# A change to a kernel

A Trainium2 kernel in raw Bass. Each change is traced through the code before it is run; then its result is given, and at the end why.

## The inputs

The reference program's inputs, by name, type and shape:

~~~text
x: float32 [1, 256, 256, 128]
L0_conv_mask: float32 [1, 256, 256]
L0_conv_ln_w: float32 [128]
L0_conv_ln_b: float32 [128]
L0_conv_w_tri: float32 [128, 4]
L0_conv_w_q: float32 [128, 128]
L0_conv_w_k: float32 [128, 128]
L0_conv_w_v: float32 [128, 128]
L0_conv_w_g: float32 [128, 128]
L0_conv_b_g: float32 [128]
L0_conv_w_o: float32 [128, 128]
L0_conv_b_o: float32 [128]
L1_conv_in_proj_w: float32 [512, 128]
L1_conv_conv_w: float32 [256, 1, 3, 3]
L1_conv_conv_b: float32 [256]
L1_conv_x_proj_w: float32 [4, 40, 256]
L1_conv_dt_projs_w: float32 [4, 256, 8]
L1_conv_dt_projs_b: float32 [4, 256]
L1_conv_A_logs: float32 [1024, 16]
L1_conv_Ds: float32 [1024]
L1_conv_ln_w: float32 [256]
L1_conv_ln_b: float32 [256]
L1_conv_out_proj_w: float32 [128, 256]
~~~

## The kernel

This version passes the check below. Parts that the changes do not touch are left out, as marked.

~~~python
import math
from contextlib import ExitStack
import concourse.bass as bass
from concourse import mybir
P = 128
ALU = mybir.AluOpType
ACT = mybir.ActivationFunctionType
F32 = mybir.dt.float32
BF16 = mybir.dt.bfloat16
def wait(eng, sem, value):
    if not (isinstance(value, int) and value <= 0):
        eng.wait_ge(sem, value)
def turns(n, h, more=0):
    return (n - h) * 8 + 16 * more
def layer0(nc, T, N):
    HD, NH = 32, 4
    NT = N // P
    x_rows = T["x"][0]
    xnT = nc.dram_tensor("l0_xnT", [N // 2, P, 2 * N], F32, kind="Internal").ap()
    trid = nc.dram_tensor("l0_tri", [NH, N, N], F32, kind="Internal").ap()
    maskd = nc.dram_tensor("l0_mask", [3, N, N], BF16, kind="Internal").ap()
    with ExitStack() as ctx:
        def sb(name, shape, dt=F32):
            return ctx.enter_context(nc.sbuf_tensor(name, shape, dt))
# ... lines 25 to 35 left out
        with ExitStack() as c:
            CH, TOK = 2 * N // P, P
            xin = c.enter_context(nc.sbuf_tensor("xin", [P, 2, TOK, P], F32))
            st = c.enter_context(nc.sbuf_tensor("gst", [P, 32, CH, 6], F32))
            mvg = c.enter_context(nc.sbuf_tensor("mvg", [P, 32, 2], F32))
            dev = c.enter_context(nc.sbuf_tensor("dev", [P, 32], F32))
            std = c.enter_context(nc.sbuf_tensor("std", [P, 32], F32))
            ps = c.enter_context(nc.psum_tensor("ps_stat", [P, 2, 512], F32))
            s_x = [c.enter_context(nc.semaphore(f"s_x0{h}")) for h in range(2)]
            s_w = c.enter_context(nc.semaphore("s_w0"))
            s_red = c.enter_context(nc.semaphore("s_red"))
            s_v = c.enter_context(nc.semaphore("s_v0"))
            s_p = c.enter_context(nc.semaphore("s_p0"))
            s_s = c.enter_context(nc.semaphore("s_s0"))
# ... lines 50 to 52 left out
                def _(sp):
                    for k in range(CH):
                        wait(sp, s_red, k - 1)
                        sp.dma_start(xin[:, k % 2].rearrange("p t c -> p (t c)"), xv[:, k]).then_inc(s_x[k % 2], 16)
                        if k == 0:
                            sp.dma_start(ident0[:], T["ident"]).then_inc(s_w, 16)
                            sp.dma_start(lw[:], T["l0_ln_w"].rearrange("(p o) -> p o", o=1)).then_inc(s_w, 16)
                            sp.dma_start(lb[:], T["l0_ln_b"].rearrange("(p o) -> p o", o=1)).then_inc(s_w, 16)
                    sp.wait_ge(s_w, 48)
# ... lines 62 to 87 left out
                def _(pe):
                    pe.wait_ge(s_v, 1)
                    pe.matmul(ps[:, 0, 0:32], mean_w[:], mvg[:, :, 0], start=True, stop=True).then_inc(s_p, 1)
                    pe.wait_ge(s_v, 4)
                    pe.matmul(ps[:, 1, 0:32], mean_w[:], dev[:], start=True, stop=True).then_inc(s_p, 1)
                @block.scalar
                def _(act):
                    act.wait_ge(s_p, 2)
                    nc.scalar.activation(std[:], ps[:, 1, 0:32], ACT.Sqrt, bias=eps0[:]).then_inc(s_s, 1)
        with ExitStack() as c:
            W2 = 2 * NT
            NP = N // 2
            BUFS = 4
            xt = c.enter_context(nc.sbuf_tensor("xt", [P, BUFS, W2, P], F32))
            xh = c.enter_context(nc.sbuf_tensor("xh", [P, BUFS, W2, P], F32))
            bs = c.enter_context(nc.sbuf_tensor("bs", [P, BUFS, W2, 6], F32))
            mv0 = c.enter_context(nc.sbuf_tensor("mv0", [P, BUFS, W2, 2], F32))
            sd = c.enter_context(nc.sbuf_tensor("sd", [P, BUFS, W2], F32))
            xo = c.enter_context(nc.sbuf_tensor("xo", [P, BUFS, W2 * P], F32))
            tr = c.enter_context(nc.sbuf_tensor("tr", [NH, BUFS, W2 * P], F32))
            wtri = c.enter_context(nc.sbuf_tensor("wtri", [P, NH], F32))
            mk = c.enter_context(nc.sbuf_tensor("mk", [P, NT, N], F32))
            mk1 = c.enter_context(nc.sbuf_tensor("mk1", [P, NT, N], F32))
            mb = c.enter_context(nc.sbuf_tensor("mb", [P, 3, NT, N], BF16))
            pt = c.enter_context(nc.psum_tensor("pt", [P, 2, 512], F32))
            pb = c.enter_context(nc.psum_tensor("pb", [NH, 2, 512], F32))
            s_w = c.enter_context(nc.semaphore("s_wB"))
            s_x = [c.enter_context(nc.semaphore(f"s_xB{h}")) for h in range(BUFS)]
            s_gn = c.enter_context(nc.semaphore("s_gn"))
            s_bn = c.enter_context(nc.semaphore("s_bn"))
            s_sd = c.enter_context(nc.semaphore("s_sd"))
            s_rc = c.enter_context(nc.semaphore("s_rc"))
            s_ln = c.enter_context(nc.semaphore("s_lnB"))
            s_t = c.enter_context(nc.semaphore("s_tB"))
            s_xo = c.enter_context(nc.semaphore("s_xo"))
            s_b = c.enter_context(nc.semaphore("s_bB"))
            s_tr = c.enter_context(nc.semaphore("s_tr"))
            s_so = [c.enter_context(nc.semaphore(f"s_so{h}")) for h in range(BUFS)]
            s_st = [c.enter_context(nc.semaphore(f"s_stB{h}")) for h in range(BUFS)]
            s_m = c.enter_context(nc.semaphore("s_mB"))
            s_mo = c.enter_context(nc.semaphore("s_moB"))
# ... lines 129 to 141 left out
            def dmas(n, h, more=0):
                return (n - h) * 16 // BUFS + 16 * more if isinstance(n, int) else (n - h) * (16 // BUFS) + 16 * more
# ... lines 144 to 148 left out
                    def load(n, h):
                        wait(sp, s_gn, n * 2 - 7)
                        src = x_rows[bass.ds(2 * n, 2)] if not isinstance(n, int) else x_rows[2 * n:2 * n + 2]
                        sp.dma_start(xt[:, h], src.rearrange("r (a p) c -> p (r a) c", p=P)).then_inc(s_x[h], 16)
                    def store_xn(n, h):
                        sp.wait_ge(s_xo, n + 1)
                        sp.dma_start(xnT[n] if isinstance(n, int) else xnT[bass.ds(n, 1)].rearrange("o p t -> (o p) t"), xo[:, h]).then_inc(s_so[h], 16)
                    def store_bias(n, h):
                        sp.wait_ge(s_tr, n + 1)
                        dst = trid[:, bass.ds(2 * n, 2), :] if not isinstance(n, int) else trid[:, 2 * n:2 * n + 2, :]
                        sp.dma_start(dst, tr[:, h].rearrange("h (r n) -> h r n", r=2)).then_inc(s_st[h], 16)
                    def turn(t, h, stages):
                        if not (isinstance(t, int) and t + 2 >= NP):
                            load(t + 2, (h + 2) % BUFS)
                        if "mid" in stages:
                            store_xn(t - 1, (h - 1) % BUFS)
                        if "end" in stages:
                            store_bias(t - 2, (h - 2) % BUFS)
# ... lines 167 to 177 left out
                def _(pool):
                    def turn(n, h, stages):
                        if "new" not in stages:
                            return
                        pool.wait_ge(s_x[h], dmas(n, h, 1))
                        wait(pool, s_t, n - 3)
                        nc.gpsimd.tensor_tensor(xh[:, h], xt[:, h], gmx[:].unsqueeze(1).to_broadcast([P, W2, P]), ALU.subtract).then_inc(s_gn, 1)
                        pool.wait_ge(s_gn, n * 2 + 1)
                        nc.gpsimd.tensor_tensor(xh[:, h], xh[:, h], grx[:].unsqueeze(1).to_broadcast([P, W2, P]), ALU.mult).then_inc(s_gn, 1)
                    pairs(pool, turn)
# ... lines 188 to 257 left out
        with ExitStack() as c:
            def sc(name, shape, dt=F32):
                return c.enter_context(nc.sbuf_tensor(name, shape, dt))
            def sem(name):
                return c.enter_context(nc.semaphore(name))
# ... lines 263 to 288 left out
            banks = c.enter_context(nc.psum_tensor("banks", [P, 8, 512], F32))
# ... lines 290 to 311 left out
            def all_rows(eng, turn):
                turn(0, 0, ("new",))
                turn(1, 1, ("new", "mid"))
                for r in (2, 3, 4):
                    turn(r, r % 2, ("new", "mid", "end"))
                with eng.Fori(2, N // 2 - 1) as i:
                    turn(2 * i + 1, 1, ("new", "mid", "end"))
                    turn(2 * i + 2, 0, ("new", "mid", "end"))
                turn(N - 1, 1, ("new", "mid", "end"))
                turn(N, 0, ("mid", "end"))
                turn(N + 1, 1, ("end",))
# ... lines 323 to 335 left out
                    def load_row(r, h):
                        sp.dma_start(xn[:, h], xnT[bass.ds((r - h) // 2, 1), :, h * N:h * N + N].rearrange("o p t -> (o p) t")).then_inc(s_xn[h], 16)
                        for d in range(NH):
                            sp.dma_start(mrow[HD * d:HD * d + 3, h], maskd[:, bass.ds(r, 1), :].rearrange("q o n -> q (o n)")).then_inc(s_mk[h], 16)
# ... lines 340 to 368 left out
                    def turned(r, h):
                        for d in range(NH):
                            pe.wait_ge(s_ex, r * NH + (d + 1))
                            for k in range(NT):
                                for a in range(NT):
                                    mm = pe.transpose(banks[:, 2 + d, (k * NT + a) * P:(k * NT + a + 1) * P],
                                                      ss[:, h, d, a, k * P:(k + 1) * P], ident0[:])
                            mm.then_inc(s_tf, 1)
                    def sums(r, h, d):
                        if d == 0:
                            wait(pe, s_gs, r)
                            pe.wait_ge(s_ve, r * 2 + 1)
                        pe.wait_ge(s_ta if d % 2 else s_tv, r * 2 + (d // 2 + 1))
                        for k in range(NT):
                            mm = pe.matmul(ps_o[HD * d:HD * d + HD, 0:N], vv[:, h, k, HD * d:HD * d + HD], pT[:, d, k],
                                           start=(k == 0), stop=(k == NT - 1))
                        if d == NH - 1:
                            mm.then_inc(s_o, 1)
# ... lines 387 to 397 left out
                    def turn_factors(r):
                        pe.wait_ge(s_dn, r * 2 + 2)
                        wait(pe, s_xe, r - 1)
                        for a in range(NT):
                            mm = pe.transpose(ps_x[:, a * P:(a + 1) * P], den[:, a].rearrange("p h d -> p (h d)"), ident0[:])
                        mm.then_inc(s_gt, 1)
                    def output(r, h):
                        pe.wait_ge(s_gs, r + 1)
                        pe.wait_ge(s_xr[h], turns(r, h, 1))
                        pe.wait_ge(s_fc, min(r + 2, N) if isinstance(r, int) else r + 2)
                        wait(pe, s_xe, r)
                        for a in range(NT):
                            dst = ps_x[:, N + a * P:N + (a + 1) * P]
                            pe.matmul(dst, wo0[:], goT[:, h, a * P:(a + 1) * P], start=True, stop=False)
                            mm = pe.matmul(dst, xr[:, h, a], ident0[:], start=False, stop=True)
                        mm.then_inc(s_xf, 1)
# ... lines 414 to 471 left out
                    def factors(r, h):
                        dve.wait_ge(s_ex, r * NH + NH)
                        dve.wait_ge(s_ge, r + 1)
                        wait(dve, s_gt, r)
                        nc.vector.scalar_tensor_tensor(out=den[:].rearrange("p a h d -> p (a h) d"),
                                                       in0=ge[:, h].rearrange("p a (h d) -> p (a h) d", h=NH), scalar=1.0,
                                                       in1=se[:, h].rearrange("p a h -> p (a h)").unsqueeze(2).to_broadcast([P, NT * NH, HD]),
                                                       op0=ALU.add, op1=ALU.mult).then_inc(s_dn, 1)
                        dve.wait_ge(s_dn, r * 2 + 1)
                        nc.vector.reciprocal(den[:], den[:]).then_inc(s_dn, 1)
                    def gated(r, h):
                        dve.wait_ge(s_o, r + 1)
                        dve.wait_ge(s_fc, r + 1)
                        wait(dve, s_xf, r - 1)
                        nc.vector.tensor_tensor(goT[:, h], ps_o[:, 0:N], fT[:], ALU.mult).then_inc(s_gs, 1)
# ... lines 487 to 516 left out
                    def minus(r, h, d):
                        dve.wait_ge(s_sm, r * NH + (d + 1))
                        nc.vector.tensor_scalar(nmx[:, h, d], mx[:, h, d], -1.0, None, ALU.mult).then_inc(s_nm, 1)
# ... lines 520 to 533 left out
        with ExitStack() as c:
            RN = 8
            NC = N // RN
            xa = c.enter_context(nc.sbuf_tensor("xa", [P, 2, RN, N], F32))
            xb = c.enter_context(nc.sbuf_tensor("xb", [P, 2, RN, N + 2], F32))
            z = c.enter_context(nc.sbuf_tensor("z", [P, N + 2], F32))
            s_i = c.enter_context(nc.semaphore("s_iN"))
            s_x = [c.enter_context(nc.semaphore(f"s_xN{h}")) for h in range(2)]
            s_n = c.enter_context(nc.semaphore("s_nN"))
            s_o = [c.enter_context(nc.semaphore(f"s_oN{h}")) for h in range(2)]
            s_z = c.enter_context(nc.semaphore("s_zN"))
            def chunks(eng, step):
                step(0, 0)
                step(1, 1)
                with eng.Fori(1, NC // 2) as i:
                    step(2 * i, 0)
                    step(2 * i + 1, 1)
            with nc.Block() as block:
                @block.sync
                def _(sp):
                    sp.wait_ge(s_i, 1)
                    for edge in (0, N + 1):
                        sp.dma_start(T["xgp"][:, edge], z[:]).then_inc(s_z, 16)
                    def step(k, h):
                        wait(sp, s_n, k - 1)
                        sp.dma_start(xa[:, h], T["x1T"][:, bass.ds(RN * k, RN), :]).then_inc(s_x[h], 16)
                    chunks(sp, step)
                    sp.wait_ge(s_z, 32)
                @block.scalar
                def _(act):
                    def step(k, h):
                        act.wait_ge(s_n, k + 1)
                        act.dma_start(T["xgp"][:, bass.ds(RN * k + 1, RN), :], xb[:, h]).then_inc(s_o[h], 16)
                    chunks(act, step)
                    for h in range(2):
                        act.wait_ge(s_o[h], 8 * NC)
                @block.vector
                def _(dve):
                    nc.vector.memset(z[:], 0.0)
                    nc.vector.memset(xb[:], 0.0).then_inc(s_i, 1)
                    dve.wait_ge(s_i, 1)
                    def step(k, h):
                        dve.wait_ge(s_x[h], turns(k, h, 1))
                        wait(dve, s_o[h], turns(k, h))
                        nc.vector.tensor_scalar(xb[:, h, :, 1:N + 1], xa[:, h], gm[:], gs[:], ALU.subtract, ALU.mult).then_inc(s_n, 1)
                    chunks(dve, step)
def layer1(nc, T, H, W):
    NB_ROW = W // 32
    NB = (H // 16) * NB_ROW
    KS = (0, 2, 1, 3)
    TABLES = "natural_log_exp_and_others"
    NST = 16
    UN = 4 * NST
    HB = 4
    PLAIN_ODD = (5, 13)
    C_EVEN = ()
    def turned(v):
        return v % 2 == 1 and v % NST not in PLAIN_ODD
    def c_pool(v):
        return v % 2 == 1 or v % NST in C_EVEN
    def turned_of(v):
        return sum(turned(w) for w in range(v))
    def plain_of(v):
        return v - turned_of(v)
    def c_pool_of(v):
        return sum(c_pool(w) for w in range(v))
    def c_dve_of(v):
        return v - c_pool_of(v)
    def before(of, v, b):
        return (b * 4 + v // NST) * of(NST) + of(v % NST)
    NT, NP, NCP, NCD = turned_of(UN), plain_of(UN), c_pool_of(UN), c_dve_of(UN)
    with ExitStack() as ctx:
        def sb(name, shape, dt=F32):
            return ctx.enter_context(nc.sbuf_tensor(name, shape, dt))
        def sem(name):
            return ctx.enter_context(nc.semaphore(name))
        dA = ctx.enter_context(nc.psum_tensor("dA", [P, 2, 512], F32))
        dbx = ctx.enter_context(nc.psum_tensor("dbx", [P, 2, 512], F32))
        yps = ctx.enter_context(nc.psum_tensor("yps", [P, 4, 256], F32))
        cps = ctx.enter_context(nc.psum_tensor("cps", [P, 512], F32))
        misc = ctx.enter_context(nc.psum_tensor("misc", [P, 512], F32))
# ... lines 615 to 667 left out
        bscr = nc.dram_tensor("l1_bscr", [2, 2 * NST, 512], F32, kind="Internal").ap()
        with ExitStack() as c2:
            def sb2(name, shape, dt=F32):
                return c2.enter_context(nc.sbuf_tensor(name, shape, dt))
# ... lines 672 to 681 left out
            s_ld = c2.enter_context(nc.semaphore("s_ld1"))
            s_ld2 = c2.enter_context(nc.semaphore("s_ld2"))
            s_zero = c2.enter_context(nc.semaphore("s_zero1"))
            s_v = c2.enter_context(nc.semaphore("s_v1"))
            s_scaled = c2.enter_context(nc.semaphore("s_scaled"))
            s_tp = c2.enter_context(nc.semaphore("s_tp1"))
            s_cp = c2.enter_context(nc.semaphore("s_cp1"))
            s_a = c2.enter_context(nc.semaphore("s_a1"))
# ... lines 690 to 702 left out
                        (opw, T["out_proj_w"]),
                        (ident[:], T["ident"]),
                        (pfwd[:], T["pfwd"]),
                        (pbwd[:], T["pbwd"].rearrange("o l q -> l o q")),
                        (selF, T["selc"]),
                    ]
                    for dst, src in loads:
                        sp.dma_start(dst, src, allow_slow_non_contiguous=True).then_inc(s_ld, 16)
                    sp.wait_ge(s_zero, 1)
                    for k in range(4):
                        for f in range(2):
                            sp.dma_start(dpw[:, k, f, 96:104], T["dt_projs_w"][k, f * P:(f + 1) * P, :]).then_inc(s_ld2, 16)
                    sp.wait_ge(s_ld, 16 * 14)
                    sp.wait_ge(s_ld2, 16 * 8)
                @block.vector
                def _(dve):
                    nc.vector.memset(dpw, 0.0).then_inc(s_zero, 1)
                    nc.vector.memset(wx[:], 0.0).then_inc(s_v, 1)
                    nc.vector.memset(zeros[:], 0.0)
                    nc.vector.memset(xdbl[:], 0.0)
                    nc.vector.memset(dA[:], 0.0)
                    nc.vector.memset(dAs[:], 0.0)
                    nc.vector.memset(epsc[:], 1e-5)
                    dve.wait_ge(s_ld, 16 * 14)
                    dve.wait_ge(s_v, 1)
                    for f in range(2):
                        for t in range(9):
                            last = nc.vector.tensor_scalar(tmpw[:, f * 9 + t], win[:, f], cw[:, f, t:t + 1], None, ALU.mult)
                    last.then_inc(s_scaled, 1)
                    nc.vector.tensor_copy(selc[:], selF)
                    nc.vector.tensor_scalar(dtc[:], dtb[:], -1.0, 20.0, ALU.mult, ALU.add)
                    nc.vector.tensor_tensor(dsum[:], dsr[:, 0], dsr[:, 1], ALU.add).then_inc(s_v, 1)
                    dve.wait_ge(s_v, 2)
                    nc.vector.tensor_tensor(dsum[:], dsum[:], dsr[:, 2], ALU.add).then_inc(s_v, 1)
                    dve.wait_ge(s_v, 3)
                    nc.vector.tensor_tensor(dsum[:], dsum[:], dsr[:, 3], ALU.add).then_inc(s_v, 1)
                    nc.vector.tensor_scalar(nident[:], ident[0:96, 0:96], -1.0, None, ALU.mult)
                    dve.wait_ge(s_v, 4)
                    for f in range(2):
                        nc.vector.tensor_scalar(dsd[:, f], ident[:], dsum[:, f:f + 1], None, ALU.mult)
                    dve.wait_ge(s_a, 1)
                    nc.vector.tensor_scalar(aneg[:], a4[:], -1.0, None, ALU.mult)
                    wcf = wconv.rearrange("p f t c -> p (f t) c")
                    for n in range(18):
                        dve.wait_ge(s_tp, n + 1)
                        nc.vector.tensor_copy(wcf[:, n], misc[:, 0:P]).then_inc(s_cp, 1)
                    n = 18
                    for f in range(2):
                        dve.wait_ge(s_tp, n + 1)
                        nc.vector.tensor_copy(wz[:, f], misc[:, 0:P]).then_inc(s_cp, 1)
                        n += 1
                    for k in range(4):
                        for f in range(2):
                            dve.wait_ge(s_tp, n + 1)
                            for r in (0, 32, 64):
                                nc.vector.tensor_copy(wx[:, k, f, r:r + NST], misc[:, 8 + NST:8 + 2 * NST])
                            nc.vector.tensor_copy(wx[:, k, f, 16:32], misc[:, 8:8 + NST])
                            nc.vector.tensor_copy(wx[:, k, f, 96:104], misc[:, 0:8]).then_inc(s_cp, 1)
                            n += 1
                    for k in range(4):
                        for f in range(2):
                            dve.wait_ge(s_tp, n + 1)
                            nc.vector.tensor_copy(wdt[:, k, f], misc[0:104, 0:P]).then_inc(s_cp, 1)
                            n += 1
                    for f in range(2):
                        dve.wait_ge(s_tp, n + 1)
                        nc.vector.tensor_copy(wo[:, f], misc[:, 0:P]).then_inc(s_cp, 1)
                        n += 1
                @block.scalar
                def _(act):
                    act.wait_ge(s_ld, 16 * 14)
                    nc.scalar.activation(a4[:], a4[:], ACT.Exp).then_inc(s_a, 1)
                @block.tensor
                def _(pe):
                    pe.wait_ge(s_ld, 16 * 14)
                    pe.wait_ge(s_ld2, 16 * 8)
                    pe.wait_ge(s_scaled, 1)
                    n = 0
                    srcs = [tmpw[:, t] for t in range(18)] + [win[:, 2], win[:, 3]]
                    srcs += [xpw[:, k, f * P:(f + 1) * P] for k in range(4) for f in range(2)]
                    srcs += [dpw[:, k, f] for k in range(4) for f in range(2)]
                    srcs += [opw[:, f * P:(f + 1) * P] for f in range(2)]
                    for src in srcs:
                        if n:
                            pe.wait_ge(s_cp, n)
                        rows, cols = src.shape[0], src.shape[1]
                        pe.transpose(misc[0:cols, 0:rows], src, ident[0:rows, 0:rows]).then_inc(s_tp, 1)
                        n += 1
        s_dec = sem("s_dec")
        s_inp = sem("s_inp")
        s_scan = sem("s_scan")
        s_hc = sem("s_hc")
        s_hcp = sem("s_hcp")
        s_cld = [sem(f"s_cld{q}") for q in range(2)]
        s_xld = sem("s_xld")
        s_fill = sem("s_fill")
        s_dba = sem("s_dba")
        s_cf = sem("s_cf")
        s_ce = sem("s_ce")
        s_cb = sem("s_cb")
        s_y = sem("s_y")
        s_yout = sem("s_yout")
        s_bst = sem("s_bst")
        s_bld = [sem(f"s_bld{q}") for q in range(2)]
        s_soft = sem("s_soft")
        s_dtu = sem("s_dtu")
        s_mf = sem("s_mf")
        s_me = sem("s_me")
        s_xg = sem("s_xg")
        s_x1 = sem("s_x1")
        s_x1w = sem("s_x1w")
        s_silu = sem("s_silu")
        s_stat = sem("s_stat")
        s_rs = sem("s_rs")
        s_nm = sem("s_nm")
        s_ln = sem("s_ln")
        s_g = sem("s_g")
        s_ot = sem("s_ot")
        XPROJ, DT0, DT1 = (0, 16, 32, 49), (4, 20, 36, 52), (6, 22, 38, 54)
        OUT_AT = 41
        DTU_AT = (9, 25, 41, 57)
        JOBS = {}
        for q in range(4):
            kind = "pre" if q == 3 else "own"
            JOBS[XPROJ[q]] = (kind, "xproj", (q + 1) % 4)
            JOBS[XPROJ[q] + 1] = (kind, "split", (q + 1) % 4, 1)
            JOBS[XPROJ[q] + 2] = (kind, "split", (q + 1) % 4, 2)
            JOBS[DT0[q]] = (kind, "dt", (q + 1) % 4, 0)
            JOBS[DT1[q]] = (kind, "dt", (q + 1) % 4, 1)
        for q, u in enumerate((3, 10)):
            JOBS[u] = ("post", "unpermute", q)
        for q, u in enumerate((19, 35)):
            JOBS[u] = ("post", "turn_back", q)
        JOBS[OUT_AT] = ("post", "out", 0)
        for f, u in enumerate((8, 9)):
            JOBS[u] = ("own", "gate", f)
        TAPS = ((0, 2, 4, 6, 8, 9), (0, 2, 3, 4, 5, 6, 7, 8, 9))
        for f, u in enumerate((11, 24)):
            for t in range(len(TAPS[f]) - 1):
                JOBS[u + t] = ("pre", "conv", f, t)
        for q, u in enumerate((43, 44)):
            JOBS[u] = ("pre", "to_pixels", q)
        for p, u in enumerate((45, 46, 47, 48)):
            JOBS[u] = ("pre", "permute", p)
        SIDE = {}
        for q in range(4):
            kind = "pre" if q == 3 else "own"
            for k, at in enumerate((4, 10, 12)):
                SIDE[16 * q + at] = (kind, (q + 1) % 4, k)
        DS_AT, LN_AT, GATED_AT, SILU_AT = (7, 8, 9, 10), 12, 39, 40
        def fills(job):
            return not (job[1] == "conv" and job[3] < len(TAPS[job[2]]) - 2)
        def order(kinds):
            return [JOBS[u] for u in sorted(JOBS) if JOBS[u][0] in kinds and fills(JOBS[u])]
        PRE = order(("pre",))
        FIRST, FULL = order(("pre", "own")), order(("pre", "own", "post"))
        LAST = order(("own", "post"))
        POST = order(("post",))
        class Phase:
            def __init__(self, kinds, jobs, b, before):
                self.kinds, self.jobs, self.b, self.before = kinds, jobs, b, before
            def misc(self, job):
                return self.before + self.jobs.index(job) + 1
            def has(self, job):
                return job is not None and job[0] in self.kinds
        def phases(eng, emit):
            n = len(PRE)
            emit(Phase(("pre", "own"), FIRST, 0, n))
            n += len(FIRST)
            if NB > 2:
                with eng.Fori(1, NB - 1) as b:
                    emit(Phase(("pre", "own", "post"), FULL, b, (b - 1) * len(FULL) + n))
            n += (NB - 2) * len(FULL)
            emit(Phase(("own", "post"), LAST, NB - 1, n))
            return n + len(LAST)
        PRO = Phase(("pre",), PRE, -1, 0)
        pre_slots = [u for u in sorted(JOBS) if JOBS[u][0] == "pre"]
        post_slots = [u for u in sorted(JOBS) if JOBS[u][0] == "post"]
        xgp = T["xgp"]
        x1d = T["x1T"]
        outd = T["out"]
        def row0(b):
            return b // NB_ROW * 8 if not isinstance(b, int) else (b // NB_ROW) * 8
        def col0(b):
            return b % NB_ROW * 32
        with nc.Block() as block:
            @block.sync
            def _(sp):
                def load_xg(b):
                    for s in range(2):
                        for q in range(2):
                            sp.dma_start(xg[:, s, 5 * q:5 * q + 5, :],
                                         xgp[:, bass.ds(row0(b) + (s * (H // 2) + 5 * q), 5), bass.ds(col0(b), 34)]).then_inc(s_xg, 16)
                def load_x1(b):
                    for s in range(2):
                        sp.dma_start(x1[:, s], x1d[:, bass.ds(row0(b) + s * (H // 2), 8), bass.ds(col0(b), 32)]).then_inc(s_x1, 16)
                def write_b(ph, step, b):
                    n = b * 4 + step
                    sp.wait_ge(s_me, ph.misc(("own" if step else "pre", "xproj", step)))
                    sp.dma_start(bscr[step % 2], xdbl[0:32, step % 2, :]).then_inc(s_bst, 16)
                    sp.wait_ge(s_bst, n * 16 + 16)
                def load_b(q, b):
                    step = q // 2
                    if not (isinstance(b, int) and 8 * b + q < 2):
                        sp.wait_ge(s_inp, before(plain_of, 8 * q - 9, b))
                    sp.dma_start(bb[:, q % 2], bscr[step % 2, NST + 8 * (q % 2):NST + 8 * (q % 2) + 8:2].partition_broadcast(P)).then_inc(s_bld[q % 2], 16)
                def load_c(q, b):
                    step = q // 2
                    if not (isinstance(b, int) and 8 * b + q < 2):
                        sp.wait_ge(s_hcp, before(c_pool_of, 8 * q - 8, b))
                    sp.dma_start(cc[:, q % 2], bscr[step % 2, 8 * (q % 2) + 1:8 * (q % 2) + 8:2].partition_broadcast(P)).then_inc(s_cld[q % 2], 16)
                def load_x(step, b):
                    n = b * 4 + step
                    if not (isinstance(n, int) and n < 1):
                        last = max(PLAIN_ODD + C_EVEN)
                        sp.wait_ge(s_hcp, before(c_pool_of, 16 * step - 16 + last + 1 + last % 2, b))
                    rows = [NST + st for st in PLAIN_ODD] + list(C_EVEN)
                    for k, row in enumerate(rows):
                        sp.dma_start(bx[:, k], bscr[step % 2, row].partition_broadcast(P)).then_inc(s_xld, 16)
                def store(b):
                    for s in range(2):
                        for w in range(4):
                            dst = outd[0, bass.ds(row0(b) + s * (H // 2), 8), bass.ds(col0(b) + 8 * w, 8), :]
                            sp.dma_start(dst, outt[64 * s:64 * s + 64, w, :]).then_inc(s_ot, 16)
                sp.sem_inc(s_ot, 16)
                load_xg(0)
                write_b(PRO, 0, 0)
                load_x(0, 0)
                for q in range(2):
                    load_b(q, 0)
                    load_c(q, 0)
                def body(ph):
                    b = ph.b
                    if "post" in ph.kinds:
                        load_x1(b - 1)
                    write_b(ph, 1, b)
                    load_b(2, b)
                    load_c(2, b)
                    if "pre" in ph.kinds:
                        sp.wait_ge(s_mf, ph.misc(("own", "gate", 1)))
                        load_xg(b + 1)
                    load_b(3, b)
                    load_x(1, b)
                    load_c(3, b)
                    write_b(ph, 2, b)
                    load_b(4, b)
                    load_c(4, b)
                    load_b(5, b)
                    load_x(2, b)
                    load_c(5, b)
                    write_b(ph, 3, b)
                    load_b(6, b)
                    load_c(6, b)
                    if "post" in ph.kinds:
                        sp.wait_ge(s_me, ph.misc(("post", "out", 0)))
                        store(b - 1)
                    load_b(7, b)
                    load_x(3, b)
                    load_c(7, b)
                    if "pre" in ph.kinds:
                        write_b(ph, 0, b + 1)
                        load_b(0, b + 1)
                        load_c(0, b + 1)
                        load_b(1, b + 1)
                        load_x(0, b + 1)
                        load_c(1, b + 1)
                phases(sp, body)
                load_x1(NB - 1)
                sp.wait_ge(s_me, len(PRE) + len(FIRST) + (NB - 2) * len(FULL) + len(LAST) + len(POST))
                store(NB - 1)
                sp.wait_ge(s_ot, 16 * 8 * NB + 16)
            @block.tensor
            def _(pe):
                def job(ph, j, b):
                    kind, what = j[0], j[1]
                    if what == "conv" and j[3] > 0:
                        pass
                    else:
                        n = ph.misc(j if fills(j) else ("pre", "conv", j[2], len(TAPS[j[2]]) - 2)) - 1
                        if not (isinstance(n, int) and n == 0):
                            pe.wait_ge(s_me, n)
                    if what == "conv":
                        f, slot = j[2], j[3]
                        if f == 0 and slot == 0:
                            pe.wait_ge(s_xg, b * 64 + 64)
                        for t in range(TAPS[f][slot], TAPS[f][slot + 1]):
                            dy, dx = t // 3, t % 3
                            mm = pe.matmul(misc[:, :], wconv[:, f, t], xg[:, :, dy:dy + 8, dx:dx + 32],
                                           start=(t == 0), stop=(t == 8))
                        if t == 8:
                            mm.then_inc(s_mf, 1)
                    elif what == "to_pixels":
                        q = j[2]
                        pe.wait_ge(s_silu, b + 1)
                        for p in range(2):
                            for f in range(2):
                                mm = pe.transpose(misc[:, (2 * p + f) * P:(2 * p + f + 1) * P], xc[:, f, 2 * q + p], ident[:])
                        mm.then_inc(s_mf, 1)
                    elif what == "permute":
                        p = j[2]
                        for f in range(2):
                            mm = pe.matmul(misc[:, f * 256:f * 256 + 256], xcT[:, p, f * P:(f + 1) * P], pfwd[:], start=True, stop=True)
                        mm.then_inc(s_mf, 1)
                    elif what == "xproj":
                        step = j[2]
                        for f in range(2):
                            mm = pe.matmul(misc[0:104, :], wx[:, KS[step], f], xs[:, KS[step] % 2, f],
                                           start=(f == 0), stop=(f == 1))
                        mm.then_inc(s_mf, 1)
                    elif what == "dt":
                        step, f = j[2], j[3]
                        pe.matmul(misc[:, :], wdt[:, KS[step], f], xdbl[0:104, step % 2], start=True, stop=True).then_inc(s_mf, 1)
                    elif what == "gate":
                        pe.matmul(misc[:, :], wz[:, j[2]], xg[:, :, 1:9, 1:33], start=True, stop=True).then_inc(s_mf, 1)
                    elif what == "split":
                        pe.matmul(misc[0:96, :], nident[:], part[:, j[2] % 2], start=False, stop=True,
                                  skip_group_check=True).then_inc(s_mf, 1)
                    elif what == "unpermute":
                        q = j[2]
                        pe.wait_ge(s_yout, b * 4 + 4)
                        for p in range(2):
                            for o in range(2):
                                mm = pe.matmul(misc[:, p * 256:p * 256 + 256], pbwd[:, o], yT[:, 2 * q + p, o * 256:o * 256 + 256],
                                               start=(o == 0), stop=(o == 1))
                        mm.then_inc(s_mf, 1)
                    elif what == "turn_back":
                        q = j[2]
                        if q == 0:
                            pe.wait_ge(s_ln, b + 1)
                        for f in range(2):
                            for p in range(2):
                                mm = pe.transpose(misc[:, (2 * f + p) * P:(2 * f + p + 1) * P], yp[:, 2 * q + p, f * P:(f + 1) * P], ident[:])
                        mm.then_inc(s_mf, 1)
                    elif what == "out":
                        pe.wait_ge(s_g, b + 1)
                        pe.wait_ge(s_x1w, b + 1)
                        for p in range(4):
                            dst = misc[:, p * P:(p + 1) * P]
                            for f in range(2):
                                pe.matmul(dst, g[:, f, p * P:(p + 1) * P], wo[:, f], start=(f == 0), stop=False)
                            mm = pe.matmul(dst, x1w[:, p * P:(p + 1) * P], ident[:], start=False, stop=True)
                        mm.then_inc(s_mf, 1)
                def spread_c(ph, u):
                    step = u // NST
                    if u % NST == 0:
                        pe.wait_ge(s_me, ph.misc(("own" if step else "pre", "split", step, 2)))
                    pe.matmul(cps[:, :], selc[:, u % NST], part[:, u // NST % 2], start=True, stop=True).then_inc(s_cb, 1)
                def side(step, k, b):
                    n = b * 4 + step
                    if k == 0:
                        for p in range(4):
                            mm = pe.transpose(cps[:, p * P:(p + 1) * P], xdbl[:, step % 2, p * P:(p + 1) * P], ident[:])
                    else:
                        if k == 1:
                            pe.wait_ge(s_dtu, n + 1)
                        for p in range(2):
                            for f in range(2):
                                at = (2 * (k - 1) + p) * P
                                mm = pe.transpose(cps[:, (2 * p + f) * P:(2 * p + f + 1) * P], dtu[:, step % 2, f, at:at + P], ident[:])
                    mm.then_inc(s_cf, 1)
                def fill(v, b):
                    pe.wait_ge(s_dba, b * NT + (turned_of(v) + 1))
                    wait(pe, s_scan, b * UN + (v - 1))
                    for p in range(4):
                        for f in range(2):
                            mm = pe.transpose(dbx[:, f, p * P:(p + 1) * P], dbT[:, turned_of(v) % 2, p, f * P:(f + 1) * P], ident[:])
                    mm.then_inc(s_fill, 1)
                def total(u, b):
                    if c_pool(u):
                        pe.wait_ge(s_hcp, b * NCP + (c_pool_of(u) + 1))
                    else:
                        pe.wait_ge(s_hc, b * NCD + (c_dve_of(u) + 1))
                    first = u % 32 == 0
                    for p in range(4):
                        if first and p % 2 == 0 and (u or not (isinstance(b, int) and b == 0)):
                            pe.wait_ge(s_yout, b * 4 + (2 if u else 0) - 1 + p // 2)
                        for f in range(2):
                            mm = pe.matmul(yps[:, p, f * P:(f + 1) * P], hc[:, u % HB, f * 512 + p * P:f * 512 + (p + 1) * P],
                                           ident[:], is_transpose=True, start=first and p % 2 == 0 and f == 0,
                                           stop=(u % 32 == 31), skip_group_check=True)
                    mm.then_inc(s_y, 1)
                    if u in DS_AT:
                        p = DS_AT.index(u)
                        for f in range(2):
                            pe.matmul(yps[:, p, f * P:(f + 1) * P], xs[:, 0, f, p * P:(p + 1) * P], dsd[:, f],
                                      start=False, stop=False, skip_group_check=True)
                def at(ph, kind):
                    return {"pre": ph.b + 1, "own": ph.b, "post": ph.b - 1}[kind]
                def job_of(ph, u):
                    j = JOBS.get(u)
                    if ph.has(j):
                        job(ph, j, at(ph, j[0]))
                for u in pre_slots:
                    job(PRO, JOBS[u], 0)
                for k in range(3):
                    if k:
                        pe.wait_ge(s_ce, k)
                    side(0, k, 0)
                pe.wait_ge(s_ce, 3)
                spread_c(PRO, 0)
                fill(1, 0)
                def body(ph):
                    b = ph.b
                    last = "pre" not in ph.kinds
                    for u in range(0, UN, 2):
                        if turned(u + 3) and u + 3 < UN:
                            fill(u + 3, b)
                        elif u + 3 > UN and not last:
                            fill(u + 3 - UN, b + 1)
                        if u:
                            total(u - 1, b)
                        elif not (isinstance(b, int) and b == 0):
                            total(UN - 1, b - 1)
                        if not c_pool(u):
                            pe.wait_ge(s_hc, b * NCD + (c_dve_of(u) + 1))
                        c = SIDE.get(u)
                        if ph.has(c):
                            side(c[1], c[2], at(ph, c[0]))
                        job_of(ph, u)
                        total(u, b)
                        if ph.has(c):
                            pe.wait_ge(s_ce, (at(ph, c[0]) * 4 + c[1]) * 3 + (c[2] + 1))
                        if u + 2 < UN and not c_pool(u + 2):
                            spread_c(ph, u + 2)
                        elif u + 2 == UN and not last:
                            spread_c(ph, 0)
                        job_of(ph, u + 1)
                n = phases(pe, body)
                total(UN - 1, NB - 1)
                for u in post_slots:
                    job(Phase(("post",), POST, NB, n), JOBS[u], NB - 1)
            @block.scalar
            def _(act):
                def take(ph, j, b):
# ... lines 1137 to 1157 left out
                    elif what == "xproj":
                        n = b * 4 + j[2]
                        wait(act, s_bst, n * 16 - 16)
                        nc.scalar.copy(xdbl[0:104, j[2] % 2], misc[0:104, :])
                        wait(act, s_cb, n * (NCD // 4) - NCD // 4)
# ... lines 1163 to 1182 left out
                def silus(ph, conv, gate, b):
                    nc.scalar.preload_act_table(ACT.Silu)
                    act.wait_ge(s_me, ph.misc(("pre", "conv", 1, len(TAPS[1]) - 2) if conv else ("own", "gate", 1)))
                    if gate:
                        wait(act, s_g, b)
                        last = nc.scalar.activation(sz[:], zraw[:], ACT.Silu)
                    if conv:
                        last = nc.scalar.activation(xc[:], xc[:], ACT.Silu)
                    last.then_inc(s_silu, 1)
                    nc.scalar.preload_act_table_set(TABLES)
                def rstd_of(b):
                    act.wait_ge(s_stat, b * 2 + 2)
                    nc.scalar.activation(rstd[:], mv[:, :, 1], ACT.Ln, bias=epsc[:]).then_inc(s_rs, 1)
                    act.wait_ge(s_rs, b * 2 + 1)
                    nc.scalar.activation(rstd[:], rstd[:], ACT.Exp, scale=-0.5).then_inc(s_rs, 1)
                def ln_apply(b):
                    act.wait_ge(s_nm, b * 2 + 2)
                    for p in range(4):
                        last = nc.scalar.activation(yp[:, p], yp[:, p], ACT.Identity, bias=nmr[:, p:p + 1], scale=rstd[:, p:p + 1])
                    last.then_inc(s_ln, 1)
# ... lines 1203 to 1221 left out
                def side(step, k, b):
                    n = b * 4 + step
                    act.wait_ge(s_cf, n * 3 + (k + 1))
                    if k == 0:
                        nc.scalar.copy(bT[:, step % 2], cps[:].rearrange("p (w n) -> p w n", w=4)[:, :, NST:2 * NST]).then_inc(s_ce, 1)
                    else:
                        nc.scalar.copy(dtuT[:, step % 2, 2 * k - 2:2 * k], cps[:].rearrange("p (w c) -> p w c", w=2)).then_inc(s_ce, 1)
                def scale(v, b, blocks):
                    step, st = v // NST, v % NST
                    if st == 1:
                        act.wait_ge(s_ce, (b * 4 + step) * 3 + (2 + blocks[-1] // 2))
                    if blocks[0] == 0:
                        wait(act, s_fill, b * NT + (turned_of(v) - 1))
                    for p in blocks:
                        last = nc.scalar.mul(dbT[:, turned_of(v) % 2, p], dtuT[:, step % 2, p], bT[:, step % 2, p, st:st + 1])
                    if blocks[-1] == 3:
                        last.then_inc(s_dba, 1)
                def residual(b):
                    act.wait_ge(s_x1, b * 32 + 32)
                    nc.scalar.copy(x1w.rearrange("p (w r x) -> p r w x", w=4, x=8),
                                   x1[:].rearrange("p s y (w x) -> p (s y) w x", x=8)).then_inc(s_x1w, 1)
                def order_out(o, b):
                    act.wait_ge(s_y, b * UN + 32 * (o + 1))
                    for h in range(2):
                        nc.scalar.copy(yT[:, 2 * h:2 * h + 2, 256 * o:256 * o + 256],
                                       yps[:, 2 * h:2 * h + 2]).then_inc(s_yout, 1)
# ... lines 1248 to 1258 left out
                def take_of(ph, u):
                    j = JOBS.get(u)
                    if ph.has(j):
                        take(ph, j, {"pre": ph.b + 1, "own": ph.b, "post": ph.b - 1}[j[0]])
                def body(ph):
                    b = ph.b
                    last = "pre" not in ph.kinds
                    for u in range(0, UN, 2):
                        if u + 2 < UN:
                            decay(ph, u + 2, b)
                        elif not last:
                            decay(ph, 0, b + 1)
                        take_of(ph, u - 1)
                        if u + 3 < UN:
                            decay(ph, u + 3, b)
                        elif not last:
                            decay(ph, 1, b + 1)
                        if u == SILU_AT:
                            silus(ph, not last, True, b)
                        c = SIDE.get(u)
                        v, at = (u + 5, b) if u + 5 < UN else (u + 5 - UN, b + 1)
                        scaled = turned(v) and (u + 5 < UN or not last)
                        if scaled:
                            scale(v, at, (0, 1))
                            if not (ph.has(c) and c[2] == 2):
                                scale(v, at, (2, 3))
                        if ph.has(c):
                            side(c[1], c[2], b + 1 if c[0] == "pre" else b)
                            if scaled and c[2] == 2:
                                scale(v, at, (2, 3))
                        if u == 0 and "post" in ph.kinds:
                            order_out(1, b - 1)
                        if u == 32:
                            order_out(0, b)
                        take_of(ph, u)
                        if "post" in ph.kinds:
                            if u == LN_AT + 2:
                                rstd_of(b - 1)
                            if u == LN_AT + 4:
                                ln_apply(b - 1)
                            if u == LN_AT + 16:
                                residual(b - 1)
# ... lines 1301 to 1311 left out
                def softplus(step, f, b):
                    n = b * 4 + step
                    dve.wait_ge(s_soft, n * 6 + (3 * f + 3))
                    if f == 0:
                        wait(dve, s_dtu, n - 1)
                    nc.vector.scalar_tensor_tensor(out=dtv[:, step % 2, f], in0=misc[:], scalar=dtb[:, KS[step], f:f + 1], in1=vab[:, f],
                                                   op0=ALU.add, op1=ALU.max).then_inc(s_me, 1)
# ... lines 1319 to 1335 left out
                def times_c(v, b):
                    dve.wait_ge(s_scan, b * UN + (v + 1))
                    dve.wait_ge(s_cb, b * NCD + (c_dve_of(v) + 1))
                    wait(dve, s_y, b * UN + (v + 1 - HB))
                    nc.vector.tensor_tensor(hc[:, v % HB].rearrange("p (f c) -> p f c", f=2),
                                            hst[:, v % 4].rearrange("p (f c) -> p f c", f=2),
                                            cps[:].unsqueeze(1).to_broadcast([P, 2, 512]), ALU.mult).then_inc(s_hc, 1)
                def ln_stats(ph, b):
                    dve.wait_ge(s_me, ph.misc(("post", "unpermute", 1)))
                    for p in range(4):
                        last = nc.vector.bn_stats(bst[:, p], yp[:, p])
                    last.then_inc(s_stat, 1)
                    dve.wait_ge(s_stat, b * 2 + 1)
                    nc.vector.memset(held[:], 0.0)
                    for p in range(4):
                        last = nc.vector.bn_aggr(mv[:, p], bst[:, p])
                    last.then_inc(s_stat, 1)
# ... lines 1353 to 1355 left out
                def body(ph):
                    b = ph.b
                    last = "pre" not in ph.kinds
                    for u in range(UN):
                        if u + 1 < UN:
                            scan(u + 1, b)
                        elif not last:
                            scan(0, b + 1)
                        if not c_pool(u):
                            times_c(u, b)
                        j = JOBS.get(u - 2)
                        if ph.has(j) and j[1] == "dt":
                            softplus(j[2], j[3], b + 1 if j[0] == "pre" else b)
                        if "post" in ph.kinds and u == LN_AT:
                            ln_stats(ph, b - 1)
# ... lines 1371 to 1402 left out
                def ln_shift(b):
                    pool.wait_ge(s_rs, b * 2 + 2)
                    nc.gpsimd.tensor_tensor(nmr[:], mv[:, :, 0], rstd[:], ALU.mult).then_inc(s_nm, 1)
                    pool.wait_ge(s_nm, b * 2 + 1)
                    nc.gpsimd.tensor_tensor(nmr[:], zeros[:, 0:4], nmr[:], ALU.subtract).then_inc(s_nm, 1)
                def dtu_of(ph, step, b):
                    pool.wait_ge(s_me, ph.misc(("own" if step else "pre", "dt", step, 1)))
                    nc.gpsimd.tensor_tensor(dtu[:, step % 2], dtv[:, step % 2], xs[:, KS[step] % 2], ALU.mult).then_inc(s_dtu, 1)
                def gated(ph, b):
                    pool.wait_ge(s_me, ph.misc(("post", "turn_back", 1)))
                    nc.gpsimd.tensor_tensor(g[:], g[:], sz[:].rearrange("p f w c -> p f (w c)"), ALU.mult).then_inc(s_g, 1)
# ... lines 1414 to 1416 left out
                def body(ph):
                    b = ph.b
                    last = "pre" not in ph.kinds
                    for u in range(0, UN, 2):
                        if c_pool(u):
                            times_c(u, b)
                            times_c(u + 1, b)
                        for v in (u + 4, u + 5):
                            if v % 2 == 0 or v % NST in PLAIN_ODD:
                                if v < UN:
                                    inputs(v, b)
                                elif not last:
                                    inputs(v - UN, b + 1)
                        if not c_pool(u):
                            times_c(u + 1, b)
                        for q in range(4):
                            if u + 1 == DTU_AT[q] and not (q == 3 and last):
                                dtu_of(ph, (q + 1) % 4, b + 1 if q == 3 else b)
                        if "post" in ph.kinds:
                            if u + 1 == LN_AT + 3:
                                ln_shift(b - 1)
                            if u + 1 == GATED_AT:
                                gated(ph, b - 1)
# ... lines 1440 to 1444 left out
    def hilbert(n, x, y):
        d, s = 0, n // 2
        while s > 0:
            rx = 1 if x & s > 0 else 0
            ry = 1 if y & s > 0 else 0
            d += s * s * (3 * rx ^ ry)
            if ry == 0:
                if rx == 1:
                    x, y = s - 1 - x, s - 1 - y
                x, y = y, x
            s //= 2
        return d
    order = np.argsort(np.array([hilbert(8, x, y) for y in range(8) for x in range(8)]))
# ... lines 1458 to 1470 left out
def build(nc, given, out, N):
    x1T = nc.dram_tensor("x1T", [P, N, N], F32, kind="Internal").ap()
    xgp = nc.dram_tensor("xgp", [P, N + 2, N + 2], F32, kind="Internal").ap()
    first = {name[len("L0_conv_"):]: ap for name, ap in given.items() if name.startswith("L0_conv_")}
    second = {name[len("L1_conv_"):]: ap for name, ap in given.items() if name.startswith("L1_conv_")}
    consts = {name: given[name] for name in ("ident", "group", "pfwd", "pbwd", "selc")}
    layer0(nc, {**first, **consts, "l0_ln_w": first["ln_w"], "l0_ln_b": first["ln_b"], "x": given["x"], "x1T": x1T, "xgp": xgp}, N)
    layer1(nc, {**second, **consts, "x1T": x1T, "xgp": xgp, "out": out}, N, N)
def kernel(**inputs):
# ... lines 1480 to 1485 left out
    for name, a in list(inputs.items()) + list(shape_constants().items()):
        a = _np.ascontiguousarray(a)
        arrays[f"in_{name}_dram"] = a
        given[name] = nc.dram_tensor(f"in_{name}_dram", a.shape, _mybir.dt.from_np(a.dtype), kind="ExternalInput").ap()
    N = inputs["x"].shape[1]
    build(nc, given, nc.dram_tensor("out_0_dram", (1, N, N, P), _mybir.dt.float32, kind="ExternalOutput").ap(), N)
# ... lines 1492 to 1494 left out
~~~

## The check

Each version is built for the chip and then run in the instruction-level simulator with its race detector on. The run must end, and the outputs must be finite and agree with the reference within bounds. A version can fail by a data race, a semaphore race, a deadlock, NaN or inf, wrong values, a read of memory that it has not written, or a refusal by the build. The simulator fills memory that was never written with NaN and refuses most reads of bytes that still belong to an earlier tile.

## Change 1, to the kernel above

~~~diff
--- before.py
+++ after.py
@@ -900,11 +900,12 @@
                     n = b * 4 + step
                     sp.wait_ge(s_me, ph.misc(("own" if step else "pre", "xproj", step)))
                     sp.dma_start(bscr[step % 2], xdbl[0:32, step % 2, :]).then_inc(s_bst, 16)
-                    sp.wait_ge(s_bst, n * 16 + 16)
                 def load_b(q, b):
                     step = q // 2
                     if not (isinstance(b, int) and 8 * b + q < 2):
                         sp.wait_ge(s_inp, before(plain_of, 8 * q - 9, b))
+                    if q % 2 == 0:
+                        sp.wait_ge(s_bst, (b * 4 + step) * 16 + 16)
                     sp.dma_start(bb[:, q % 2], bscr[step % 2, NST + 8 * (q % 2):NST + 8 * (q % 2) + 8:2].partition_broadcast(P)).then_inc(s_bld[q % 2], 16)
                 def load_c(q, b):
                     step = q // 2
@@ -927,10 +928,10 @@
                 sp.sem_inc(s_ot, 16)
                 load_xg(0)
                 write_b(PRO, 0, 0)
-                load_x(0, 0)
                 for q in range(2):
                     load_b(q, 0)
                     load_c(q, 0)
+                load_x(0, 0)
                 def body(ph):
                     b = ph.b
                     if "post" in ph.kinds:
~~~

### Trace

1. The diff, hunk by hunk.
 - `write_b` loses `sp.wait_ge(s_bst, n * 16 + 16)`. The variable `n` stays but is unused. Touched: `s_bst`, DRAM `bscr[step % 2]`, SBUF `xdbl`.
 - `load_b` gains, for even `q`, a wait on `s_bst` for `(b * 4 + step) * 16 + 16`, after the `s_inp` wait and before the DMA that reads `bscr`.
 - In the prologue `load_x(0, 0)` moves from before the `q` loop to after it. Touched: `bx`, `bscr[0]`, `s_xld`.

2. Does each write meet its wait before a reader? In the prologue, `write_b(PRO, 0, 0)` adds 16 to `s_bst`. Next comes `load_b(0, 0)`: `8 * b + q` is 0, so the `s_inp` wait is skipped, but the new test stands outside that `if`. With `q % 2 == 0` and step 0 it waits for 16. `load_c(0)`, `load_b(1)`, `load_c(1)` and `load_x(0, 0)` follow it on the same queue. Had `load_x` stayed in front, it would have read `bscr[0]` before the data landed; the third hunk prevents that.

3. Body of the first phase, b = 0. `write_b(ph, 1, 0)` is followed at once by `load_b(2, 0)`: step 1, wait for (0+1)*16+16 = 32, the removed value at n = 1. `load_c(2)`, `load_b(3)`, `load_x(1)`, `load_c(3)` come after. `write_b(ph, 2, 0)` then `load_b(4, 0)`: step 2, 48. `write_b(ph, 3, 0)` then `load_b(6, 0)`: step 3, 64. `write_b(ph, 0, 1)` then `load_b(0, 1)`: step 0, (4+0)*16+16 = 80; removed value with n = 4: 80. There `load_x(0, b + 1)` already sits behind `load_b(1, b + 1)`.

4. A middle trip, b = 5 from the `Fori`: the steps want 22*16 = 352, 368, 384, then b+1 = 6 gives 24*16+16 = 400. Writes before that: n = 0 to 24, 25 of them, 400. The last phase has only steps 1 to 3, ending at ((NB-1)*4+3)*16+16 = 64*NB, and 4*NB writes have been issued. No odd `q` opens a step, so no write lacks its wait.

5. Can two writes share `s_bst` in flight, making a wait ambiguous? DMAs finish on several engines independently, and the Trainium skill's DMA page warns that a shared count can be filled by a later transfer. Write n+1 is issued only after the `load_b` that waited for all of write n. ScalarE's `wait(act, s_bst, n * 16 - 16)` at xproj n wants writes 0 to n-2. At n = 3 that is 32, and write 2, which could add beyond 32, is issued only after `sp` saw 32. The threshold keeps a single meaning.

6. The source of the write: is `xdbl[0:32, step % 2]` still protected from the copy that reuses its half? That copy, `nc.scalar.copy(xdbl[0:104, j[2] % 2], ...)`, stands behind the same ScalarE wait, which does not depend on the removed sync wait.

7. Could the order `s_inp` first, `s_bst` second form a cycle? At `load_b(2, 0)`, `before(plain_of, 7, 0)` is 5 (units 0, 2, 4, 5, 6). Previously `sp` waited for `s_bst` and then for the same 5, with no issue between them. The DMA of `write_b` is issued before both waits and completes without `sp`, so both thresholds must be met before the same next instruction either way. At `load_b(4, 0)` the count is 10 + 5 = 15, the same argument.

8. Does unit 5 starve because `load_x(0, 0)` is later? It needs `bx`, filled by two DMAs, 32 on `s_xld`. The four loads ahead of it skip `s_inp` and `s_hcp` since `8 * b + q` is 0 or 1, so the only wait in front is 16 on `s_bst`. `load_x` is issued before the body's first wait. The `inputs` function is left out, but its supply order on `s_xld` is unchanged: step 0's pair, then step 1's.

9. Reuse of `bscr[0]` by `write_b(ph, 2, 0)`: `load_x(0, 0)` must have finished reading. `load_x(1, 0)` first waits for `s_hcp` at `before(c_pool_of, 15, 0)` = 7, products through unit 13, the last `bx` user. How `inputs` waits on `s_xld` is not printed, but the move alters no wait there and the gate stands between the load and the write.

10. Operands, shapes and space do not change. The new value is ordinary arithmetic on `b`, like the old one.

11. Weighing: no fault is met. The riskiest access is the prologue's read of `bscr[0]` by `load_x(0, 0)`, now without a wait inside `write_b`; it is closed by `sp.wait_ge(s_bst, (b * 4 + step) * 16 + 16)` in `load_b(0, 0)`, earlier on the same queue. The forecast is that this version passes.

Verdict before the run: it passes the check (chance of passing: 96 in 100).

### Result

The version passed the check.

## Why change 1 passed

A near version failed with a data race:

~~~text
RaceCondition: Single-core race (core 0)
READ(l1_bscr) without proper synchronization with prior op WRITE(l1_bscr) that updates s_bst to 16, but this READ only waited on s_bst >= 0. Both are SDMA packets (numbered per (queue, engine) ring, over the whole run, in the order their producers registered them): prior is packets on HWDGE queue of SP (qSPDynamicHW) engines 0,1,2,3,4,5,6,7,8,9,10,11,12,13,14,15 (#2258 on engine 0); current is packets on HWDGE queue of SP (qSPDynamicHW) engines 0,1,2,3,4,5,6,7,8,9,10,11,12,13,14,15 (#2259 on engine 0): the two DMAs spray these bytes over their engines differently (or the simulator does not kno [cut]
[cut]
~~~

From that version to this one:

~~~diff
--- before.py
+++ after.py
@@ -929,8 +929,8 @@
                 load_xg(0)
                 write_b(PRO, 0, 0)
-                load_x(0, 0)
                 for q in range(2):
                     load_b(q, 0)
                     load_c(q, 0)
+                load_x(0, 0)
                 def body(ph):
                     b = ph.b
~~~

The removed `sp.wait_ge(s_bst, n * 16 + 16)` was the one wait that stood between each write of `bscr` and every read after it. The change keeps it right because `load_b` with even `q` now waits for `(b * 4 + step) * 16 + 16`, the same value as before, and such a `load_b` is the first reader after every `write_b`: q = 2, 4 and 6 in the body, q = 0 for the next block.

The prologue is the place where this could most easily have broken. There `load_x(0, 0)` used to follow `write_b(PRO, 0, 0)` directly. In the near version it still did, so its DMA read `bscr[0]` with no wait on `s_bst`. The message says so: a READ of `l1_bscr` after a WRITE that updates `s_bst` to 16, with only `s_bst >= 0` waited for. The pair is likely that write and the first DMA of `load_x(0, 0)`, since the packet numbers 2258 and 2259 are adjacent; the message does not name the source lines.

Moving `load_x(0, 0)` below the `q` loop puts it behind the 16 that `load_b(0, 0)` waits for. The rule is the Trainium skill's, on its DMA page: a DMA that reads what an earlier one wrote needs that one's full completion count, and sharing a queue does not order them.

On a chip. No chip run of this version is shown, and a pass in the simulator leaves that open.

The trace in hindsight. The forecast was right. Step 2 decided it, naming the read that the move of `load_x(0, 0)` protects, though it calls that move the third hunk and the diff has two; steps 3 and 4 recount correctly (32, 48, 64, 80, and 352 to 400 at b = 5). Step 8 is false where it says "the only wait in front is 16 on `s_bst`": `write_b(PRO, 0, 0)` also puts its `s_me` wait ahead of `load_x(0, 0)`; both stood there before the change. The counts 5, 15 and 7 in steps 7 and 9 hold. Steps 8 and 9 touch the left-out `inputs`, whose wait on `s_xld` is not printed. The pass settles, for the simulator, that no cycle arises and that the reuse of `bscr` stays ordered; the near run confirms the danger named in step 2.

To carry over. When a wait moves out of a DRAM write and into one of its readers, list each place the write is issued and check that the reader carrying the wait comes first on that queue, the prologue included.
